# A change to a kernel

A Trainium2 kernel in raw Bass. Each change is traced through the code before it is run; then its result is given, and at the end why.

## The kernel

This version passes the check below. Parts that the changes do not touch are left out, as marked.

~~~python
from contextlib import ExitStack
import concourse.bass as bass
from concourse import mybir
F32 = mybir.dt.float32
I32 = mybir.dt.int32
U8 = mybir.dt.uint8
F8 = mybir.dt.float8e4
BF16 = mybir.dt.bfloat16
ALU = mybir.AluOpType
ACT = mybir.ActivationFunctionType
AX = mybir.AxisListType
def gnn_two_layers(nc, x, src, dst, ea3, ea64, wk_d, root_d, gamma0, beta0,
                   w1_d, b1_d, w2_d, b2_d, gamma1, beta1, out):
    P = 128
    N, C = x.shape
    E = src.shape[0]
    NK = wk_d.shape[0]
    HID = w1_d.shape[1]
    D = ea3.shape[1]
    SLOTS = 4
    CH = 8
    T = -(-E // (P * CH * SLOTS)) * CH * SLOTS
    NCH = T // CH
    AHEAD = SLOTS
    STEP = 2
    IDXS = STEP * CH
    GATHERED = CH * 16
    WIN = 12
    KIN = NK + 1
    ZW = KIN * WIN
    RW = CH * WIN
    NR = -(-(N + WIN) // RW)
    NPAD = NR * RW
    PN = 125
    NT = N // PN
    TPB = 7
    NB = -(-NT // TPB)
    FULL = E // P
    REST = E - FULL * P
    BLK = -(-T // P)
    LASTROWS = FULL - (BLK - 1) * P
    TB = T - (BLK - 1) * P
    PAIRS = NT * WIN
    NA = -(-(N + WIN) // 4) * 4
    MB = 2
    AB = 4 * PN
    NAB = -(-N // AB)
    SPLIT = 3
    HIGH_BITS = -0x0F0F0F10
    COUNT_SCALE = 512.0
    NOWHERE = -8192.0
    MAGIC = 12582912.0
    EPS = 1e-5
# ... lines 54 to 56 left out
    with ctx:
        def sb(name, shape, dt=F32):
            return ctx.enter_context(nc.sbuf_tensor(name, shape, dt))
        def sem(name):
            return ctx.enter_context(nc.semaphore(name))
# ... lines 62 to 78 left out
        lead = NT * NA // 4 - ends[-1]
# ... lines 80 to 89 left out
        whot = sb("whot", [P, 2, CH, ZW])
        ohp = sb("ohp", [P, 2, CH, PN], BF16)
        pair = sb("pair", [P, 2, CH, PAIRS], BF16)
        rows = sb("rows", [P, SLOTS, CH, P])
        z_sb = sb("z_sb", [P, 2, CH, KIN, WIN])
        agg = sb("agg", [P, 2, NPAD])
# ... lines 96 to 100 left out
        ident = sb("ident", [P, P])
        ones = sb("ones", [P, P])
        iota_i = sb("iota_i", [P, PAIRS], I32)
        iota_f = sb("iota_f", [P, RW])
        wk = sb("wk", [C, NK, C])
# ... lines 106 to 117 left out
        inv_cnt = sb("inv_cnt", [PN, NT])
# ... lines 119 to 132 left out
        fb_hot = sb("fb_hot", [P, RW])
# ... lines 134 to 137 left out
        x1_dram = nc.dram_tensor("x1_scratch", (N, C), F32).ap()
        ps = ctx.enter_context(nc.psum_tensor("ps", [P, 8, 512], F32))
        z_ps, t_ps, m_ps = ps[:, 0:2, :], ps[:, 2:4, :], ps[:, 4:4 + MB, :]
# ... lines 141 to 162 left out
        whot_used = sem("whot_used")
        z_done, zsb_ready = sem("z_done"), sem("zsb_ready")
        t_ready, added = sem("t_ready"), sem("added")
        m_ready = sem("m_ready")
        agg_done, adj_kept = sem("agg_done"), sem("adj_kept")
        fb_ea, fb_z, fb_zsb, fb_done = sem("fb_ea"), sem("fb_z"), sem("fb_zsb"), sem("fb_done")
        fb_fetched = [sem("fb0_fetched"), sem("fb1_fetched")]
        fb_idx_ready = [sem("fb0_idx_ready"), sem("fb1_idx_ready")]
        fb_w, fb_t = [sem("fb0_w"), sem("fb1_w")], [sem("fb0_t"), sem("fb1_t")]
        fb_step, fb_added = [sem("fb0_step"), sem("fb1_step")], [sem("fb0_added"), sem("fb1_added")]
        turned0 = sem("turned0")
        h_ready = [sem("h0_ready"), sem("h1_ready")]
        h_summed = [sem("h0_summed"), sem("h1_summed")]
        sq_summed = [sem("sq0_summed"), sem("sq1_summed")]
        sums_ready = [sem("sums0_ready"), sem("sums1_ready")]
        centred = [sem("centred0"), sem("centred1")]
        squared = [sem("squared0"), sem("squared1")]
        vars_ready = [sem("vars0_ready"), sem("vars1_ready")]
        var_ready = [sem("var0_ready"), sem("var1_ready")]
        std_ready = [sem("std0_ready"), sem("std1_ready")]
# ... lines 183 to 185 left out
        ln_var_ready = [sem("ln_var0_ready"), sem("ln_var1_ready")]
        ln_std_ready = [sem("ln_std0_ready"), sem("ln_std1_ready")]
        x1_ready, x1_stored, out_ready, out_stored = (
            sem("x1_ready"), sem("x1_stored"), sem("out_ready"), sem("out_stored"))
        table_ready, adj_summed = sem("table_ready"), sem("adj_summed")
        u_act_ready, u_dve_ready = sem("u_act_ready"), sem("u_dve_ready")
        hid_ps_ready, hid_ready, h1_ps_ready = sem("hid_ps_ready"), sem("hid_ready"), sem("h1_ps_ready")
        dve_step = sem("dve_step")
        block = ctx.enter_context(nc.Block())
        def node_major(a):
            return a.rearrange("(t p) c -> p t c", p=PN)
        def bank_tiles(b):
            return range(b * TPB, min((b + 1) * TPB, NT))
        ea64_full = ea64[0:FULL * P, :].rearrange("(t p) c -> p t c", p=P)
        adj8 = adj[:, :, :].bitcast(F8)
        @block.sync
        def _(sp):
            sp.wait_ge(pads_set, 3)
            def load_rows(tile, d, loaded, per):
                lead = (BLK - 1) * P * P
                view = d if per == 1 else d.rearrange("e d -> (e d)")
                sp.dma_start(tile[:, 0:BLK - 1], view[0:lead * per].rearrange(
                    "(b r k) -> r b k", b=BLK - 1, r=P)).then_inc(loaded, 16)
                sp.dma_start(tile[0:LASTROWS, BLK - 1], view[lead * per:FULL * P * per].rearrange(
                    "(r k) -> r k", r=LASTROWS)).then_inc(loaded, 16)
                sp.dma_start(tile[LASTROWS:LASTROWS + 1, BLK - 1, 0:REST * per],
                             view[FULL * P * per:E * per].rearrange("(r k) -> r k", r=1)).then_inc(loaded, 16)
# ... lines 213 to 216 left out
            sp.dma_start(root[:, :], root_d).then_inc(weights_loaded, 16)
            sp.dma_start(wk[:, :, :], wk_d.rearrange("k i o -> i k o")).then_inc(weights_loaded, 16)
            sp.dma_start(w1[0:C, :], w1_d).then_inc(weights_loaded, 16)
            sp.dma_start(w1[C:P, :], w1_d).then_inc(weights_loaded, 16)
# ... lines 221 to 225 left out
            def load_ea(c, s):
                sp.wait_ge(z_done, c * 2 + 2)
                sp.dma_start(rows[:, s, :, C:P], ea64_full[:, bass.ds(c * CH, CH), :]).then_inc(ea_loaded[s], 16)
            with sp.Fori(0, NCH // SLOTS - 1) as i:
                for s in range(SLOTS):
                    load_ea(i * SLOTS + s, s)
            for s in range(SLOTS - 1):
                load_ea(NCH - SLOTS + s, s)
            sp.wait_ge(z_done, NCH * 2)
            sp.dma_start(rows[0:REST, SLOTS - 1, CH - 1, C:P], ea64[FULL * P:E, :]).then_inc(ea_rest_loaded, 16)
            sp.wait_ge(ea_rest_loaded, 16)
            sp.dma_start(rows[:, SLOTS - 1, 0:CH - 1, C:P], ea64_full[:, FULL - CH + 1:FULL, :]).then_inc(
                ea_loaded[SLOTS - 1], 16)
            sp.wait_ge(flag_ready, 1)
            flag = sp.value_load(missed_any[0:1, 0:1], min_val=0, max_val=1 << 30)
            with sp.If(flag > 0):
                sp.wait_ge(agg_done, 1)
                with sp.Fori(0, FULL) as t:
                    sp.wait_ge(fb_added[0], t * NR + 1)
                    sp.dma_start(rows[:, 0, 0, C:P], ea64[bass.ds(t * P, P), :]).then_inc(fb_ea, 16)
                sp.wait_ge(fb_added[0], FULL * NR + 1)
                sp.dma_start(rows[0:REST, 0, 0, C:P], ea64[FULL * P:E, :]).then_inc(fb_ea, 16)
            for b in range(NB):
                ts = bank_tiles(b)
                sp.wait_ge(out_ready, b + 1)
                sp.dma_start(node_major(out)[:, ts[0]:ts[-1] + 1, :],
                             res[:, ts[0]:ts[-1] + 1, :]).then_inc(out_stored, 16)
            sp.wait_ge(out_stored, 16 * NB)
        @block.gpsimd
        def _(pool):
            nc.gpsimd.memset(ident[:, :], 0.0).then_inc(pool_step, 1)
            nc.gpsimd.iota(iota_i[:, :], pattern=[[1, PAIRS]], base=0, channel_multiplier=0).then_inc(iota_ready, 1)
            pool.wait_ge(pool_step, 1)
# ... lines 259 to 271 left out
            def gather_again(of, layer):
                with pool.Fori(0, T) as t:
                    pool.wait_ge(fb_idx_ready[layer], t + 1)
                    pool.wait_ge(fb_added[layer], t * NR + 1)
                    pool.sem_inc(begun, 1)
                    pool.indirect_dma_start(
                        rows[:, 0, 0, 0:C], None, of,
                        bass.IndirectOffsetOnAxis(ap=fb_idx[:, 0:1], axis=0)).then_inc(fb_fetched[layer], 16)
# ... lines 280 to 290 left out
        def _(pe):
            pe.wait_ge(ident_ready, 1)
            def turn_rows(dstp, rows_of, turned):
                for b in range(BLK):
                    n = P if b < BLK - 1 else TB
                    last = nc.tensor.transpose(dstp[:, b * P:b * P + n], rows_of(b)[0:n, :], ident[0:n, 0:n])
                last.then_inc(turned, 1)
            pe.wait_ge(src_f_ready, 1)
            turn_rows(ps[:, 4, :], lambda b: src_rows_f[:, b, :], src_turned)
# ... lines 300 to 305 left out
            nc.tensor.matmul(ps[:, 4, 0:T], ones[0:1, :], base_f[0:1, 1:T + 1],
                             start=True, stop=True).then_inc(base_spread, 1)
            pe.wait_ge(ea3_loaded, 48)
            for d in range(D):
                turn_rows(ps[:, (0, 1, 7)[d], :], lambda b: ea3_rows[:, b, :, d], ea3_turned)
            pe.wait_ge(missed_ready, 1)
            nc.tensor.matmul(ps[0:1, 5, 0:1], missed_row[:, 0:1], ones[:, 0:1],
                             start=True, stop=True).then_inc(missed_summed, 1)
            pe.wait_ge(x_loaded, 16)
            for g in range(-(-NT // 4)):
# ... lines 316 to 320 left out
                last.then_inc(xt_turned, 1)
            pe.wait_ge(xt_ready, -(-NT // 4))
            pe.wait_ge(basis_in, 1)
            pe.wait_ge(weights_loaded, 96)
# ... lines 325 to 331 left out
            def count_pairs(c, t, par=0):
                if t == 0:
                    pe.wait_ge(oh_ready, c + 1)
                pe.wait_ge(adj_kept, c * CH + (t + 1))
                return nc.tensor.matmul(m_ps[0:PN, t % MB, 0:PAIRS], ohp[:, par, t, :], pair[:, par, t, :],
                                        start=True, stop=True)
            def carry_over(c, t, par):
                at = pe.value_load(bass.AP(turn, offset=c * CH + t, ap=[[T, 1], [1, 1]]))
                nc.tensor.matmul(
                    m_ps[0:PN, (t + 1) % MB, 0:PAIRS].rearrange("p (j w) -> p j w", w=WIN)[:, :, 0],
                    ohp[:, par, t, :],
                    bass.AP(pair, offset=at + (par * CH + t) * PAIRS, ap=[[2 * CH * PAIRS, P], [WIN, NT]]),
                    start=False, stop=True, skip_group_check=True).then_inc(m_ready, 1)
            def sum_ea(par, z_of):
                nc.tensor.matmul(t_ps[0:C, par, RW:2 * RW], ident[:, C:P], z_of[:, :, NK, :],
                                 start=True, stop=True)
            def through_kernel(k, par, z_of):
                return nc.tensor.matmul(t_ps[0:C, par, 0:RW], wk[:, k, :], z_of[0:C, :, k, :],
                                        start=(k == 0), stop=(k == NK - 1))
            def count_edges(par, hot_of):
                return nc.tensor.matmul(t_ps[C:P, par, 0:RW], ones[:, 0:C], hot_of[:, :, NK * WIN:ZW],
                                        start=True, stop=True)
            pe.wait_ge(t_ready, 2)
            count_pairs(0, 0).then_inc(m_ready, 1)
            count_pairs(0, 1)
            def chunk(i, s, first=False):
                c, par = i * SLOTS + s, s % 2
                prev = 1 - par
                z_prev = z_sb[:, prev, :, :, :]
                pe.wait_ge(gathered[s], i * GATHERED + GATHERED)
                pe.wait_ge(ea_loaded[s], i * 16 + 16)
                pe.wait_ge(whot_ready, c + 1)
                for t in range(CH):
                    carry_over(c, t, par)
                    if t + 2 < CH:
                        count_pairs(c, t + 2, par)
                    else:
                        count_pairs(i * SLOTS + (s + 1), t + 2 - CH, prev)
                    half = t // (CH // 2)
                    if t % (CH // 2) == 0:
                        pe.wait_ge(zsb_ready, c * 2 + (half + 1))
                    at = (t % (CH // 2)) * ZW
                    last = nc.tensor.matmul(z_ps[:, half, at:at + ZW], rows[:, s, t, :], whot[:, par, t, :],
                                            start=True, stop=True)
                    if t % (CH // 2) == CH // 2 - 1:
                        last.then_inc(z_done, 1)
                    if not first:
                        if t == 0:
                            pe.wait_ge(added, c * CH)
                            count_edges(prev, whot[:, prev, :, :]).then_inc(whot_used, 1)
                        elif t == 1:
                            pe.wait_ge(zsb_ready, c * 2 + 2)
                            sum_ea(prev, z_prev)
                        if t >= 1:
                            for k in range(max(2 * t - 3, 0), min(2 * t - 1, NK)):
                                last = through_kernel(k, prev, z_prev)
                                if k == NK - 1:
                                    last.then_inc(t_ready, 1)
            for s in range(SLOTS):
                chunk(0, s, first=(s == 0))
            with pe.Fori(1, NCH // SLOTS) as i:
                for s in range(SLOTS):
                    chunk(i, s)
            pe.wait_ge(added, NCH * CH)
            count_edges(1, whot[:, 1, :, :]).then_inc(whot_used, 1)
            pe.wait_ge(zsb_ready, NCH * 2 + 2)
            sum_ea(1, z_sb[:, 1, :, :, :])
            for k in range(NK):
                last = through_kernel(k, 1, z_sb[:, 1, :, :, :])
            last.then_inc(t_ready, 1)
            flag = pe.value_load(missed_any[0:1, 0:1], min_val=0, max_val=1 << 30)
            with pe.If(flag > 0):
                pe.wait_ge(agg_done, 1)
                with pe.Fori(0, T) as t:
                    with pe.Fori(0, NR) as r:
                        n = t * NR + r
                        pe.wait_ge(fb_fetched[0], t * 16 + 16)
                        pe.wait_ge(fb_ea, t * 16 + 16)
                        pe.wait_ge(fb_w[0], n + 1)
                        for half in range(2):
                            last = nc.tensor.matmul(
                                z_ps[:, half, 0:CH // 2 * ZW], rows[:, 0, 0, :],
                                fb_whot[:, half * (CH // 2):(half + 1) * (CH // 2), :, :].rearrange(
                                    "p w k n -> p (w k n)"), start=True, stop=True)
                        last.then_inc(fb_z, 1)
                        pe.wait_ge(fb_zsb, n + 1)
                        count_edges(0, fb_whot[:, :, :, :].rearrange("p w k n -> p w (k n)"))
                        sum_ea(0, z_sb[:, 0, :, :, :])
                        for k in range(NK):
                            last = through_kernel(k, 0, z_sb[:, 0, :, :, :])
                        last.then_inc(fb_t[0], 1)
            pe.wait_ge(agg_done, 2)
            for b in range(NB):
                for j in bank_tiles(b):
                    at = (j % TPB) * (C + 1)
                    last = nc.tensor.transpose(ps[0:PN, b, at:at + C + 1],
                                               agg[0:C + 1, 0, j * PN:(j + 1) * PN], ident[0:C + 1, 0:C + 1])
                last.then_inc(turned0, 1)
            def batch_sums(layer):
                for n, (wait, ready) in enumerate(((h_summed, sums_ready), (sq_summed, vars_ready))):
                    for b in range(NB):
                        pe.wait_ge(wait[layer], b + 1)
                        last = nc.tensor.matmul(ps[0:PN, 6 + n, 0:C], ones[0:PN, 0:PN], bank_sums[:, n, b, :],
                                                start=(b == 0), stop=(b == NB - 1))
                    last.then_inc(ready[layer], 1)
            batch_sums(0)
            def adj_part(b, j):
                return adj8[0:PN, j, b * AB:min((b + 1) * AB, N)]
            def sum_part(b, low):
                return ps[low:low + C, b, 0:min(AB, N - b * AB)]
            for tb in range(NB):
# ... lines 443 to 449 left out
            nc.tensor.matmul(ps[0:1, 7, 0:1], over_row[:, 0:1], ones[0:PN, 0:1],
                             start=False, stop=True).then_inc(over_summed, 1)
            for b in range(NAB):
                for j in range(NT):
                    last = nc.tensor.matmul(sum_part(b, C * (j % 2)), table[:, j, P:P + C], adj_part(b, j),
                                            start=False, stop=(j >= NT - 2), skip_group_check=True)
                last.then_inc(adj_summed, 1)
            pe.wait_ge(over_flag_ready, 1)
            flag1 = pe.value_load(missed_any[0:1, 1:2], min_val=0, max_val=1 << 30)
            with pe.If(flag1 > 0):
                with pe.Fori(0, T) as t:
                    with pe.Fori(0, NR) as r:
                        n = t * NR + r
                        pe.wait_ge(fb_fetched[1], t * 16 + 16)
                        pe.wait_ge(fb_w[1], n + 1)
                        nc.tensor.matmul(ps[0:C, 7, 0:RW], rows[:, 0, 0, 0:C], fb_hot[:, :],
                                         start=True, stop=True).then_inc(fb_t[1], 1)
            def hid_bank(b):
                return (7, 0)[b % 2]
            for b in range(NAB):
                n = min(AB, N - b * AB)
                pe.wait_ge(u_act_ready, b + 1)
                pe.wait_ge(u_dve_ready, b + 1)
                if b >= 2:
                    pe.wait_ge(hid_ready, b - 1)
                nc.tensor.matmul(ps[:, hid_bank(b), 0:n], w1[:, :], u[:, b * AB:b * AB + n],
                                 start=True, stop=True).then_inc(hid_ps_ready, 1)
            for b in range(NB):
                for j in bank_tiles(b):
# ... lines 479 to 484 left out
        def _(act):
            def lay_out(first, to):
                nc.scalar.copy(bass.AP(idx, offset=to, ap=[[AHEAD * CH, P], [1, IDXS]]),
                               src_col[:, bass.ds(first, IDXS)]).then_inc(idx_ready, 1)
            act.wait_ge(src_col_ready, 1)
            for n in range(AHEAD // STEP):
                lay_out(n * IDXS, n * IDXS)
            for g in range(-(-NT // 4)):
                act.wait_ge(xt_turned, g + 1)
                n = min(4, NT - 4 * g) * PN
                nc.scalar.copy(xt[:, 4 * g * PN:4 * g * PN + n], t_ps[0:C, g % 2, 0:n]).then_inc(xt_ready, 1)
            act.wait_ge(xroot_done, 1)
            for b in range(NB):
# ... lines 498 to 502 left out
            def keep_pairs(c, t):
                start = act.value_load(bass.AP(base, offset=c * CH + t, ap=[[T, 1], [1, 1]]))
                act.wait_ge(m_ready, c * CH + (t + 1))
                act.wait_ge(adj_kept, c * CH + (t + MB))
                nc.scalar.copy(bass.AP(adj, offset=start, ap=[[NT * NA, PN], [NA, NT], [1, WIN]]),
                               m_ps[0:PN, t % MB, 0:PAIRS].rearrange("p (j w) -> p j w", w=WIN)
                               ).then_inc(adj_kept, 1)
            def keep_z(c, par, half):
                if half == 0:
                    act.wait_ge(t_ready, c + 1)
                act.wait_ge(z_done, c * 2 + (2 * SLOTS + half + 1))
                n = CH // 2
                nc.scalar.copy(z_sb[:, par, half * n:(half + 1) * n, :, :],
                               z_ps[:, half, 0:n * ZW].rearrange("p (w k n) -> p w k n", w=n, k=KIN)
                               ).then_inc(zsb_ready, 1)
            with nc.Fori(0, NCH // STEP, engines=[act.engine], head_slot={act.engine: 0}) as i:
                for par in range(STEP):
                    c = i * STEP + par
                    for t in range(CH):
                        keep_pairs(c, t)
                        if t % (CH // 2) == CH // 2 - 1:
                            keep_z(c, par, t // (CH // 2))
                lay_out((i * STEP + AHEAD) * CH, (i & 1) * IDXS)
            def copy_fb_idx(layer):
                with act.Fori(0, T) as t:
                    act.wait_ge(fb_added[layer], t * NR + 1)
                    nc.scalar.copy(fb_idx[:, 0:1], src_col[:, bass.ds(t, 1)]).then_inc(fb_idx_ready[layer], 1)
                    if layer == 0:
                        with act.Fori(0, NR) as r:
                            n = t * NR + r
                            act.wait_ge(fb_z, n + 1)
                            for half in range(2):
                                m = CH // 2
                                last = nc.scalar.copy(
                                    z_sb[:, 0, half * m:(half + 1) * m, :, :],
                                    z_ps[:, half, 0:m * ZW].rearrange("p (w k n) -> p w k n", w=m, k=KIN))
                            last.then_inc(fb_zsb, 1)
            flag = act.value_load(missed_any[0:1, 0:1], min_val=0, max_val=1 << 30)
            with act.If(flag > 0):
                act.wait_ge(agg_done, 1)
                copy_fb_idx(0)
            def batch_and_layer_norm(layer):
                for b in range(NB):
                    ts = bank_tiles(b)
                    act.wait_ge(centred[layer], b + 1)
                    nc.scalar.activation(sq[:, ts[0]:ts[-1] + 1, :], h[:, ts[0]:ts[-1] + 1, :],
                                         ACT.Square).then_inc(squared[layer], 1)
                act.wait_ge(var_ready[layer], 1)
                nc.scalar.activation(std[:, :], var[:, :], ACT.Sqrt).then_inc(std_ready[layer], 1)
                if layer == 0:
                    for b in range(NB):
                        ts = bank_tiles(b)
                        act.wait_ge(y_ready, b + 1)
                        nc.scalar.activation(sq[:, ts[0]:ts[-1] + 1, :], h[:, ts[0]:ts[-1] + 1, :],
                                             ACT.Exp).then_inc(exp_ready, 1)
                for b in range(NB):
                    ts = bank_tiles(b)
                    act.wait_ge(ln_centred[layer], b + 1)
                    nc.scalar.activation(sq[:, ts[0]:ts[-1] + 1, :], h[:, ts[0]:ts[-1] + 1, :],
                                         ACT.Square).then_inc(ln_squared[layer], 1)
                act.wait_ge(ln_var_ready[layer], 1)
                nc.scalar.activation(ln_std[:, :], ln_var[:, :], ACT.Sqrt).then_inc(ln_std_ready[layer], 1)
            batch_and_layer_norm(0)
            act.wait_ge(over_flag_ready, 1)
            flag1 = act.value_load(missed_any[0:1, 1:2], min_val=0, max_val=1 << 30)
            with act.If(flag1 > 0):
                act.wait_ge(x1_ready, NB)
                act.dma_start(node_major(x1_dram), x1[:, :, :]).then_inc(x1_stored, 16)
                copy_fb_idx(1)
                act.wait_ge(fb_done, 1)
            for b in range(NAB):
                n = min(AB, N - b * AB)
                act.wait_ge(adj_summed, b + 1)
                nc.scalar.activation(u[C:P, b * AB:b * AB + n], ps[C:P, b, 0:n], ACT.Copy,
                                     scale=COUNT_SCALE).then_inc(u_act_ready, 1)
            for b in range(NAB):
                n = min(AB, N - b * AB)
                act.wait_ge(hid_ps_ready, b + 1)
                nc.scalar.activation(hid[:, b * AB:b * AB + n], ps[:, (7, 0)[b % 2], 0:n], ACT.Relu,
                                     bias=b1[:, 0:1]).then_inc(hid_ready, 1)
            batch_and_layer_norm(1)
        @block.vector
        def _(dve):
            steps = [0]
            def then_wait(instruction):
                steps[0] += 1
                instruction.then_inc(dve_step, 1)
                dve.wait_ge(dve_step, steps[0])
            nc.vector.memset(src_rows[0:TB, BLK - 1, :], 0).then_inc(pads_set, 1)
            nc.vector.memset(dst_rows[0:TB, BLK - 1, :], int(NOWHERE)).then_inc(pads_set, 1)
            nc.vector.memset(ea3_rows[0:TB, BLK - 1, :, :], 0.0).then_inc(pads_set, 1)
            nc.vector.memset(ones[:, :], 1.0).then_inc(ones_ready, 1)
            nc.vector.memset(base_f[0:1, T:T + 1], float(N))
            nc.vector.memset(fb_rel[:, :], 0.0).then_inc(z_done, 2 * SLOTS)
# ... lines 597 to 616 left out
            dve.wait_ge(src_col_ready, 1)
            then_wait(nc.vector.tensor_scalar(srcj[:, :], srcf[:, :], 1.0 / PN, -0.496, ALU.mult, ALU.add))
            then_wait(nc.vector.tensor_scalar(srcj[:, :], srcj[:, :], MAGIC, -MAGIC, ALU.add, ALU.add))
            nc.vector.scalar_tensor_tensor(out=srcp[:, 0:T], in0=srcj[:, :], scalar=-float(PN), in1=srcf[:, :],
                                           op0=ALU.mult, op1=ALU.add)
# ... lines 622 to 624 left out
            then_wait(nc.vector.tensor_tensor(rel[:, 0:T], dst_col[:, :], ps[:, 6, 0:T], ALU.subtract))
            then_wait(nc.vector.scalar_tensor_tensor(out=comb[:, 0:T], in0=srcj[:, :], scalar=float(WIN),
                                                     in1=rel[:, 0:T], op0=ALU.mult, op1=ALU.add))
            then_wait(nc.vector.tensor_scalar(real[:, :], dst_col[:, :], 0.0, None, ALU.is_ge))
            nc.vector.scalar_tensor_tensor(out=missed[:, :], in0=rel[:, 0:T], scalar=0.0, in1=real[:, :],
                                           op0=ALU.is_lt, op1=ALU.mult)
            nc.vector.tensor_tensor(missed2[:, :], dst_col[:, :], ps[:, 4, 0:T], ALU.is_gt)
            then_wait(nc.vector.tensor_tensor(srcf[0:1, :], base_f[0:1, 1:T + 1], base_f[0:1, 0:T], ALU.subtract))
            then_wait(nc.vector.tensor_scalar(turn[0:1, :], srcf[0:1, :], 0.0, float(WIN - 1), ALU.max, ALU.min))
            then_wait(nc.vector.tensor_tensor(missed[:, :], missed[:, :], missed2[:, :], ALU.add))
            nc.vector.tensor_scalar(steps_bad[0:1, :], srcf[0:1, :], 1.0, None, ALU.is_lt)
            then_wait(nc.vector.tensor_scalar(srcf[0:1, :], srcf[0:1, :], float(WIN - 1), None, ALU.is_gt))
            then_wait(nc.vector.tensor_tensor(missed[0:1, :], missed[0:1, :], steps_bad[0:1, :], ALU.add))
            then_wait(nc.vector.tensor_tensor(missed[0:1, :], missed[0:1, :], srcf[0:1, :], ALU.add))
            then_wait(nc.vector.tensor_tensor(missed[0:1, 0:1], missed[0:1, 0:1], base_f[0:1, 0:1], ALU.add))
            nc.vector.reduce_sum(missed_row[:, :], missed[:, :], axis=AX.X).then_inc(missed_ready, 1)
            dve.wait_ge(missed_summed, 1)
# ... lines 642 to 660 left out
            def each(v, n):
                return v.rearrange("p (t a) -> p t a", a=1).to_broadcast([P, v.shape[-1], n])
            def iota_to(n, tiles):
                return iota_ps[:, 0:n].rearrange("p (a w) -> p a w", a=1).to_broadcast([P, tiles, n])
# ... lines 665 to 677 left out
            def build_pairs(c, par, half):
                n = CH // 2
                nc.vector.tensor_tensor(pair[:, par, half * n:(half + 1) * n, :], iota_to(PAIRS, n),
                                        each(comb[:, bass.ds(c * CH + half * n, n)], PAIRS), ALU.is_equal)
            def build_sources(c, par):
                nc.vector.tensor_tensor(ohp[:, par, :, :], iota_to(PN, CH), each(srcp[:, bass.ds(c * CH, CH)], PN),
                                        ALU.is_equal).then_inc(oh_ready, 1)
            def starts_of(c, ts):
                return [dve.value_load(bass.AP(base, offset=c * CH + t, ap=[[T, 1], [1, 1]])) for t in ts]
            def add_windows(c, par, at):
                dve.wait_ge(t_ready, c + 3)
                for t in range(CH):
                    view = bass.AP(agg, offset=at[t], ap=[[2 * NPAD, P], [NPAD, 2], [1, WIN]])
                    dve.wait_ge(added, c * CH + (t + 2 * CH))
                    nc.vector.tensor_tensor(
                        view, view, t_ps[:, par, 0:2 * RW].rearrange("p (a w) -> p a w", a=2)[:, :, t * WIN:(t + 1) * WIN],
                        ALU.add).then_inc(added, 1)
# ... lines 695 to 718 left out
            def all_ranges(t, layer, into, of):
                nc.vector.tensor_copy(fb_rel[:, 0:1], dst_col[:, bass.ds(t, 1)]).then_inc(fb_step[layer], 1)
                with dve.Fori(0, NR) as r:
                    n = t * NR + r
                    dve.wait_ge(fb_step[layer], n + t + 1)
                    one_hot = nc.vector.tensor_scalar(fb_hot[:, :], iota_f[:, :], fb_rel[:, 0:1], None, ALU.is_equal)
                    one_hot.then_inc(fb_step[layer], 1)
                    dve.wait_ge(fb_step[layer], n + t + 2)
                    if layer == 0:
                        for w in range(CH):
                            last = nc.vector.tensor_tensor(
                                fb_whot[:, w, :, :],
                                fb_hot[:, w * WIN:(w + 1) * WIN].rearrange("p (a n) -> p a n", a=1
                                                                           ).to_broadcast([P, KIN, WIN]),
                                basis[:, bass.ds(t, 1), :].rearrange("p a k -> p k a").to_broadcast([P, KIN, WIN]),
                                ALU.mult)
                        last.then_inc(fb_w[0], 1)
                    else:
                        dve.sem_inc(fb_w[1], 1)
                    nc.vector.tensor_scalar(fb_rel[:, 0:1], fb_rel[:, 0:1], float(-RW), None, ALU.add)
                    dve.wait_ge(fb_t[layer], n + 1)
                    view = into(r)
                    nc.vector.tensor_tensor(view, view, of, ALU.add).then_inc(fb_added[layer], 1)
                    dve.wait_ge(fb_added[layer], n + 2)
            flag = dve.value_load(missed_any[0:1, 0:1], min_val=0, max_val=1 << 30)
            with dve.If(flag > 0):
                dve.wait_ge(agg_done, 1)
                nc.vector.memset(agg[:, :, :], 0.0).then_inc(fb_added[0], 1)
                dve.wait_ge(fb_added[0], 1)
                with dve.Fori(0, T) as t:
                    all_ranges(t, 0, lambda r: agg[:, :, bass.ds(r * RW, RW)],
                               t_ps[:, 0, 0:2 * RW].rearrange("p (a w) -> p a w", a=2))
            dve.sem_inc(agg_done, 1)
            def tiles_of(a, b):
                ts = bank_tiles(b)
                return a[:, ts[0]:ts[-1] + 1, :]
            def spread(v, b):
                return v.rearrange("p (a c) -> p a c", a=1).to_broadcast([PN, len(bank_tiles(b)), C])
            def per_node(v, b):
                ts = bank_tiles(b)
                return v[:, ts[0]:ts[-1] + 1].rearrange("p (t a) -> p t a", a=1).to_broadcast([PN, len(ts), C])
            def sum_tiles(of, n, b, done):
                nc.vector.tensor_reduce(bank_sums[:, n, b, :], tiles_of(of, b).rearrange("p t c -> p c t"),
                                        AX.X, ALU.add).then_inc(done, 1)
            def batch_norm(layer, gamma, beta):
                dve.wait_ge(sums_ready[layer], 1)
                then_wait(nc.vector.tensor_scalar(mean[:, :], ps[0:PN, 6, 0:C], 1.0 / N, None, ALU.mult))
                for b in range(NB):
                    nc.vector.tensor_tensor(tiles_of(h, b), tiles_of(h, b), spread(mean[:, :], b),
# ... lines 768 to 774 left out
                dve.wait_ge(std_ready[layer], 1)
                then_wait(nc.vector.reciprocal(std[:, :], std[:, :]))
                then_wait(nc.vector.tensor_tensor(scale[:, :], std[:, :], gamma, ALU.mult))
                for b in range(NB):
                    last = nc.vector.tensor_tensor(tiles_of(h, b), tiles_of(h, b), spread(scale[:, :], b), ALU.mult)
# ... lines 780 to 786 left out
                else:
                    then_wait(last)
            def layer_norm(layer, to, ready):
                for b in range(NB):
                    ts = bank_tiles(b)
                    last = nc.vector.tensor_reduce(ln_sum[:, ts[0]:ts[-1] + 1], tiles_of(h, b), AX.X, ALU.add)
                then_wait(last)
                then_wait(nc.vector.tensor_scalar(ln_mean[:, :], ln_sum[:, :], 1.0 / C, None, ALU.mult))
                for b in range(NB):
                    nc.vector.tensor_tensor(tiles_of(h, b), tiles_of(h, b), per_node(ln_mean, b),
# ... lines 797 to 801 left out
                then_wait(last)
                nc.vector.tensor_scalar(ln_var[:, :], ln_sum[:, :], 1.0 / C, EPS, ALU.mult, ALU.add
                                        ).then_inc(ln_var_ready[layer], 1)
                dve.wait_ge(ln_std_ready[layer], 1)
                then_wait(nc.vector.reciprocal(ln_rstd[:, :], ln_std[:, :]))
                dve.wait_ge(ln_centred[layer], NB)
                for b in range(NB):
                    nc.vector.tensor_tensor(tiles_of(to, b), tiles_of(h, b), per_node(ln_rstd, b),
                                            ALU.mult).then_inc(ready, 1)
            for b in range(NB):
                ts = bank_tiles(b)
                n = len(ts)
                dve.wait_ge(turned0, b + 1)
                turned = ps[0:PN, b, 0:n * (C + 1)].rearrange("p (t c) -> p t c", c=C + 1)
                inv = inv_cnt[:, ts[0]:ts[-1] + 1]
                then_wait(nc.vector.tensor_scalar(inv, turned[:, :, C], 1.0, None, ALU.max))
                then_wait(nc.vector.reciprocal(inv, inv))
                then_wait(nc.vector.tensor_tensor(tiles_of(h, b), turned[:, :, 0:C], per_node(inv_cnt, b), ALU.mult))
                nc.vector.tensor_tensor(tiles_of(h, b), tiles_of(h, b), tiles_of(xroot, b), ALU.add
                                        ).then_inc(h_ready[0], 1)
                dve.wait_ge(h_ready[0], b + 1)
                sum_tiles(h, 0, b, h_summed[0])
            dve.wait_ge(vecs_loaded, 80)
            batch_norm(0, vecs[:, 0, :], vecs[:, 1, :])
            for b in range(NB):
                last = nc.vector.scalar_tensor_tensor(out=tiles_of(x1, b), in0=tiles_of(h, b), scalar=0.0,
                                                      in1=tiles_of(x_nm, b), op0=ALU.max, op1=ALU.add)
# ... lines 829 to 836 left out
            for b in range(NB):
                for part in range(SPLIT):
                    left = x1 if part == 0 else sq
                    kept = tiles_of(table, b)[:, :, part * C:(part + 1) * C]
                    if part < SPLIT - 1:
                        then_wait(nc.vector.tensor_copy(kept, tiles_of(left, b)))
                        then_wait(nc.vector.tensor_tensor(tiles_of(sq, b), tiles_of(left, b), kept, ALU.subtract))
                    else:
                        nc.vector.tensor_copy(kept, tiles_of(left, b)).then_inc(table_ready, 1)
            words = adj[0:PN, :, :].bitcast(I32)
            then_wait(nc.vector.tensor_tensor(over[:, :], words[:, 0, :], words[:, 1, :], ALU.bitwise_or))
            for j in range(2, NT):
                then_wait(nc.vector.tensor_tensor(over[:, :], over[:, :], words[:, j, :], ALU.bitwise_or))
            then_wait(nc.vector.tensor_scalar(over[:, :], over[:, :], HIGH_BITS, None, ALU.bitwise_and))
            then_wait(nc.vector.tensor_scalar(over_f[:, :], over[:, :], 0.0, None, ALU.not_equal))
            nc.vector.reduce_sum(over_row[:, :], over_f[:, :], axis=AX.X).then_inc(over_ready, 1)
            dve.wait_ge(over_summed, 1)
            nc.vector.tensor_copy(missed_any[0:1, 1:2], ps[0:1, 7, 0:1]).then_inc(over_flag_ready, 1)
            dve.wait_ge(over_flag_ready, 1)
            flag1 = dve.value_load(missed_any[0:1, 1:2], min_val=0, max_val=1 << 30)
            with dve.If(flag1 > 0):
                dve.wait_ge(adj_summed, NAB)
                nc.vector.memset(ps[:, 0:NAB, :], 0.0).then_inc(fb_added[1], 1)
                dve.wait_ge(fb_added[1], 1)
                with dve.Fori(0, T) as t:
                    all_ranges(t, 1, lambda r: agg[0:C, 1, bass.ds(r * RW, RW)], ps[0:C, 7, 0:RW])
                dve.sem_inc(fb_done, 1)
            for b in range(NAB):
                n = min(AB, N - b * AB)
                dve.wait_ge(adj_summed, b + 1)
                nc.vector.scalar_tensor_tensor(out=u[0:C, b * AB:b * AB + n], in0=ps[0:C, b, 0:n],
                                               scalar=COUNT_SCALE, in1=agg[0:C, 1, b * AB:b * AB + n],
                                               op0=ALU.mult, op1=ALU.add).then_inc(u_dve_ready, 1)
            for b in range(NB):
                ts = bank_tiles(b)
                dve.wait_ge(h1_ps_ready, b + 1)
                nc.vector.tensor_tensor(tiles_of(h, b),
                                        ps[0:PN, 1 + b, 0:len(ts) * C].rearrange("p (t c) -> p t c", c=C),
                                        spread(vecs[:, 2, :], b), ALU.add).then_inc(h_ready[1], 1)
                dve.wait_ge(h_ready[1], b + 1)
                sum_tiles(h, 0, b, h_summed[1])
# ... lines 878 to 882 left out
_INS = ["x", "src", "dst", "edge_attr_3", "edge_attr_64", "L0_gnn_W", "L0_gnn_root", "L0_gnn_gamma",
        "L0_gnn_beta", "L1_gnn_W1", "L1_gnn_b1", "L1_gnn_W2", "L1_gnn_b2", "L1_gnn_bn_gamma", "L1_gnn_bn_beta"]
def kernel(**inputs):
# ... lines 886 to 890 left out
    for name in _INS:
        a = np.ascontiguousarray(inputs[name])
        arrays[f"in_{name}"] = a
        args.append(nc.dram_tensor(f"in_{name}", a.shape, mybir.dt.from_np(a.dtype), kind="ExternalInput").ap())
    out = nc.dram_tensor("out", inputs["x"].shape, F32, kind="ExternalOutput").ap()
# ... lines 896 to 899 left out
~~~

## The check

Each version is built for the chip and then run in the instruction-level simulator with its race detector on. The run must end, and the outputs must be finite and agree with the reference within bounds. A version can fail by a data race, a semaphore race, a deadlock, NaN or inf, wrong values, a read of memory that it has not written, or a refusal by the build. The simulator fills memory that was never written with NaN and refuses most reads of bytes that still belong to an earlier tile.

## Change 1, to the kernel above

~~~diff
--- before.py
+++ after.py
@@ -35,6 +35,7 @@
     NT = N // PN
     TPB = 7
     NB = -(-NT // TPB)
+    NQ = -(-NT // 4)
     FULL = E // P
     REST = E - FULL * P
     BLK = -(-T // P)
@@ -170,7 +171,8 @@
         fb_idx_ready = [sem("fb0_idx_ready"), sem("fb1_idx_ready")]
         fb_w, fb_t = [sem("fb0_w"), sem("fb1_w")], [sem("fb0_t"), sem("fb1_t")]
         fb_step, fb_added = [sem("fb0_step"), sem("fb1_step")], [sem("fb0_added"), sem("fb1_added")]
-        turned0 = sem("turned0")
+        turned0, counts_turned = sem("turned0"), sem("counts_turned")
+        counts_read, half_kept, halves_added = sem("counts_read"), sem("half_kept"), sem("halves_added")
         h_ready = [sem("h0_ready"), sem("h1_ready")]
         h_summed = [sem("h0_summed"), sem("h1_summed")]
         sq_summed = [sem("sq0_summed"), sem("sq1_summed")]
@@ -192,8 +194,17 @@
         hid_ps_ready, hid_ready, h1_ps_ready = sem("hid_ps_ready"), sem("hid_ready"), sem("h1_ps_ready")
         dve_step = sem("dve_step")
         block = ctx.enter_context(nc.Block())
+        def upper_halves(a):
+            lead = [slice(None)] * (len(a.shape) - 1)
+            return a.bitcast(BF16)[(*lead, slice(1, None, 2))]
         def node_major(a):
             return a.rearrange("(t p) c -> p t c", p=PN)
+        def quad_tiles(b):
+            return range(4 * b, min(4 * b + 4, NT))
+        def halves_of(b):
+            ts = quad_tiles(b)
+            bank, at = (b, 0) if b < NQ - 1 else (7, P)
+            return ps[0:PN, bank, at:at + len(ts) * P].rearrange("p (t a c) -> p t a c", a=2, c=C)
         def bank_tiles(b):
             return range(b * TPB, min((b + 1) * TPB, NT))
         ea64_full = ea64[0:FULL * P, :].rearrange("(t p) c -> p t c", p=P)
@@ -343,21 +354,23 @@
                     bass.AP(pair, offset=at + (par * CH + t) * PAIRS, ap=[[2 * CH * PAIRS, P], [WIN, NT]]),
                     start=False, stop=True, skip_group_check=True).then_inc(m_ready, 1)
             def sum_ea(par, z_of):
-                nc.tensor.matmul(t_ps[0:C, par, RW:2 * RW], ident[:, C:P], z_of[:, :, NK, :],
+                nc.tensor.matmul(t_ps[C:P, par, RW:2 * RW], ident[:, C:P], z_of[:, :, NK, :],
                                  start=True, stop=True)
-            def through_kernel(k, par, z_of):
-                return nc.tensor.matmul(t_ps[0:C, par, 0:RW], wk[:, k, :], z_of[0:C, :, k, :],
-                                        start=(k == 0), stop=(k == NK - 1))
+            def through_kernels(par, z_of, ready):
+                for k in range(NK):
+                    low = C * (k % 2)
+                    last = nc.tensor.matmul(t_ps[low:low + C, par, 0:RW], wk[:, k, :], z_of[0:C, :, k, :],
+                                            start=(k < 2), stop=(k >= NK - 2))
+                last.then_inc(ready, 1)
             def count_edges(par, hot_of):
-                return nc.tensor.matmul(t_ps[C:P, par, 0:RW], ones[:, 0:C], hot_of[:, :, NK * WIN:ZW],
-                                        start=True, stop=True)
+                return nc.tensor.matmul(t_ps[0:C, par, RW:2 * RW], upper_halves(ones[:, 0:C]),
+                                        upper_halves(hot_of)[:, :, NK * WIN:ZW], start=True, stop=True)
             pe.wait_ge(t_ready, 2)
             count_pairs(0, 0).then_inc(m_ready, 1)
             count_pairs(0, 1)
             def chunk(i, s, first=False):
                 c, par = i * SLOTS + s, s % 2
                 prev = 1 - par
-                z_prev = z_sb[:, prev, :, :, :]
                 pe.wait_ge(gathered[s], i * GATHERED + GATHERED)
                 pe.wait_ge(ea_loaded[s], i * 16 + 16)
                 pe.wait_ge(whot_ready, c + 1)
@@ -375,30 +388,20 @@
                                             start=True, stop=True)
                     if t % (CH // 2) == CH // 2 - 1:
                         last.then_inc(z_done, 1)
-                    if not first:
-                        if t == 0:
-                            pe.wait_ge(added, c * CH)
-                            count_edges(prev, whot[:, prev, :, :]).then_inc(whot_used, 1)
-                        elif t == 1:
-                            pe.wait_ge(zsb_ready, c * 2 + 2)
-                            sum_ea(prev, z_prev)
-                        if t >= 1:
-                            for k in range(max(2 * t - 3, 0), min(2 * t - 1, NK)):
-                                last = through_kernel(k, prev, z_prev)
-                                if k == NK - 1:
-                                    last.then_inc(t_ready, 1)
+                    if t == CH // 2 - 1 and not first:
+                        pe.wait_ge(zsb_ready, c * 2 + 2)
+                        sum_ea(prev, z_sb[:, prev, :, :, :])
+                        through_kernels(prev, z_sb[:, prev, :, :, :], t_ready)
+                pe.wait_ge(added, c * CH + CH)
+                count_edges(par, whot[:, par, :, :]).then_inc(whot_used, 1)
             for s in range(SLOTS):
                 chunk(0, s, first=(s == 0))
             with pe.Fori(1, NCH // SLOTS) as i:
                 for s in range(SLOTS):
                     chunk(i, s)
-            pe.wait_ge(added, NCH * CH)
-            count_edges(1, whot[:, 1, :, :]).then_inc(whot_used, 1)
             pe.wait_ge(zsb_ready, NCH * 2 + 2)
             sum_ea(1, z_sb[:, 1, :, :, :])
-            for k in range(NK):
-                last = through_kernel(k, 1, z_sb[:, 1, :, :, :])
-            last.then_inc(t_ready, 1)
+            through_kernels(1, z_sb[:, 1, :, :, :], t_ready)
             flag = pe.value_load(missed_any[0:1, 0:1], min_val=0, max_val=1 << 30)
             with pe.If(flag > 0):
                 pe.wait_ge(agg_done, 1)
@@ -417,16 +420,19 @@
                         pe.wait_ge(fb_zsb, n + 1)
                         count_edges(0, fb_whot[:, :, :, :].rearrange("p w k n -> p w (k n)"))
                         sum_ea(0, z_sb[:, 0, :, :, :])
-                        for k in range(NK):
-                            last = through_kernel(k, 0, z_sb[:, 0, :, :, :])
-                        last.then_inc(fb_t[0], 1)
+                        through_kernels(0, z_sb[:, 0, :, :, :], fb_t[0])
             pe.wait_ge(agg_done, 2)
-            for b in range(NB):
-                for j in bank_tiles(b):
-                    at = (j % TPB) * (C + 1)
-                    last = nc.tensor.transpose(ps[0:PN, b, at:at + C + 1],
-                                               agg[0:C + 1, 0, j * PN:(j + 1) * PN], ident[0:C + 1, 0:C + 1])
+            for b in range(NQ - 1):
+                for j in quad_tiles(b):
+                    last = nc.tensor.transpose(ps[0:PN, b, (j % 4) * P:(j % 4 + 1) * P],
+                                               agg[:, 0, j * PN:(j + 1) * PN], ident[:, :])
                 last.then_inc(turned0, 1)
+                if b == 1:
+                    nc.tensor.transpose(ps[0:PN, 7, P:2 * P], agg[:, 0, (NT - 1) * PN:N], ident[:, :])
+                    for j in range(NT):
+                        last = nc.tensor.transpose(ps[0:PN, 7, j:j + 1], agg[0:1, 1, j * PN:(j + 1) * PN],
+                                                   ident[0:1, 0:1])
+                    last.then_inc(counts_turned, 1)
             def batch_sums(layer):
                 for n, (wait, ready) in enumerate(((h_summed, sums_ready), (sq_summed, vars_ready))):
                     for b in range(NB):
@@ -462,7 +468,7 @@
                         n = t * NR + r
                         pe.wait_ge(fb_fetched[1], t * 16 + 16)
                         pe.wait_ge(fb_w[1], n + 1)
-                        nc.tensor.matmul(ps[0:C, 7, 0:RW], rows[:, 0, 0, 0:C], fb_hot[:, :],
+                        nc.tensor.matmul(ps[C:P, 7, 0:RW], rows[:, 0, 0, 0:C], fb_hot[:, :],
                                          start=True, stop=True).then_inc(fb_t[1], 1)
             def hid_bank(b):
                 return (7, 0)[b % 2]
@@ -515,14 +521,20 @@
                 nc.scalar.copy(z_sb[:, par, half * n:(half + 1) * n, :, :],
                                z_ps[:, half, 0:n * ZW].rearrange("p (w k n) -> p w k n", w=n, k=KIN)
                                ).then_inc(zsb_ready, 1)
-            with nc.Fori(0, NCH // STEP, engines=[act.engine], head_slot={act.engine: 0}) as i:
+            def two_chunks(i, first=False):
                 for par in range(STEP):
                     c = i * STEP + par
                     for t in range(CH):
                         keep_pairs(c, t)
-                        if t % (CH // 2) == CH // 2 - 1:
-                            keep_z(c, par, t // (CH // 2))
+                        if t == 0 and not (first and par == 0):
+                            keep_z(i * STEP + (par - 1), 1 - par, 1)
+                        elif t == CH // 2:
+                            keep_z(c, par, 0)
                 lay_out((i * STEP + AHEAD) * CH, (i & 1) * IDXS)
+            two_chunks(0, first=True)
+            with nc.Fori(1, NCH // STEP, engines=[act.engine], head_slot={act.engine: 0}) as i:
+                two_chunks(i)
+            keep_z(NCH - 1, 1, 1)
             def copy_fb_idx(layer):
                 with act.Fori(0, T) as t:
                     act.wait_ge(fb_added[layer], t * NR + 1)
@@ -541,6 +553,13 @@
             with act.If(flag > 0):
                 act.wait_ge(agg_done, 1)
                 copy_fb_idx(0)
+            for b in range(NQ):
+                ts = quad_tiles(b)
+                if b < NQ - 1:
+                    act.wait_ge(turned0, b + 1)
+                else:
+                    act.wait_ge(counts_read, 1)
+                nc.scalar.copy(h[:, ts[0]:ts[-1] + 1, :], halves_of(b)[:, :, 0, :]).then_inc(half_kept, 1)
             def batch_and_layer_norm(layer):
                 for b in range(NB):
                     ts = bank_tiles(b)
@@ -573,7 +592,7 @@
             for b in range(NAB):
                 n = min(AB, N - b * AB)
                 act.wait_ge(adj_summed, b + 1)
-                nc.scalar.activation(u[C:P, b * AB:b * AB + n], ps[C:P, b, 0:n], ACT.Copy,
+                nc.scalar.activation(u[0:C, b * AB:b * AB + n], ps[0:C, b, 0:n], ACT.Copy,
                                      scale=COUNT_SCALE).then_inc(u_act_ready, 1)
             for b in range(NAB):
                 n = min(AB, N - b * AB)
@@ -808,15 +827,22 @@
                 for b in range(NB):
                     nc.vector.tensor_tensor(tiles_of(to, b), tiles_of(h, b), per_node(ln_rstd, b),
                                             ALU.mult).then_inc(ready, 1)
+            def add_halves(b):
+                ts = quad_tiles(b)
+                dve.wait_ge(half_kept, b + 1)
+                nc.vector.tensor_tensor(h[:, ts[0]:ts[-1] + 1, :], h[:, ts[0]:ts[-1] + 1, :], halves_of(b)[:, :, 1, :],
+                                        ALU.add).then_inc(halves_added, 1)
             for b in range(NB):
                 ts = bank_tiles(b)
-                n = len(ts)
-                dve.wait_ge(turned0, b + 1)
-                turned = ps[0:PN, b, 0:n * (C + 1)].rearrange("p (t c) -> p t c", c=C + 1)
-                inv = inv_cnt[:, ts[0]:ts[-1] + 1]
-                then_wait(nc.vector.tensor_scalar(inv, turned[:, :, C], 1.0, None, ALU.max))
-                then_wait(nc.vector.reciprocal(inv, inv))
-                then_wait(nc.vector.tensor_tensor(tiles_of(h, b), turned[:, :, 0:C], per_node(inv_cnt, b), ALU.mult))
+                for q in range(-(-ts[0] // 4) if b else 0, ts[-1] // 4 + 1):
+                    add_halves(q)
+                if b == 0:
+                    dve.wait_ge(counts_turned, 1)
+                    nc.vector.tensor_scalar(inv_cnt[:, :], ps[0:PN, 7, 0:NT], 1.0, None, ALU.max).then_inc(counts_read, 1)
+                    dve.wait_ge(counts_read, 1)
+                    then_wait(nc.vector.reciprocal(inv_cnt[:, :], inv_cnt[:, :]))
+                dve.wait_ge(halves_added, ts[-1] // 4 + 1)
+                then_wait(nc.vector.tensor_tensor(tiles_of(h, b), tiles_of(h, b), per_node(inv_cnt, b), ALU.mult))
                 nc.vector.tensor_tensor(tiles_of(h, b), tiles_of(h, b), tiles_of(xroot, b), ALU.add
                                         ).then_inc(h_ready[0], 1)
                 dve.wait_ge(h_ready[0], b + 1)
@@ -859,13 +885,13 @@
                 nc.vector.memset(ps[:, 0:NAB, :], 0.0).then_inc(fb_added[1], 1)
                 dve.wait_ge(fb_added[1], 1)
                 with dve.Fori(0, T) as t:
-                    all_ranges(t, 1, lambda r: agg[0:C, 1, bass.ds(r * RW, RW)], ps[0:C, 7, 0:RW])
+                    all_ranges(t, 1, lambda r: agg[C:P, 1, bass.ds(r * RW, RW)], ps[C:P, 7, 0:RW])
                 dve.sem_inc(fb_done, 1)
             for b in range(NAB):
                 n = min(AB, N - b * AB)
                 dve.wait_ge(adj_summed, b + 1)
-                nc.vector.scalar_tensor_tensor(out=u[0:C, b * AB:b * AB + n], in0=ps[0:C, b, 0:n],
-                                               scalar=COUNT_SCALE, in1=agg[0:C, 1, b * AB:b * AB + n],
+                nc.vector.scalar_tensor_tensor(out=u[C:P, b * AB:b * AB + n], in0=ps[C:P, b, 0:n],
+                                               scalar=COUNT_SCALE, in1=agg[C:P, 1, b * AB:b * AB + n],
                                                op0=ALU.mult, op1=ALU.add).then_inc(u_dve_ready, 1)
             for b in range(NB):
                 ts = bank_tiles(b)
~~~

### Trace

1. The hunks, in order:
- NQ is added, with semaphores `counts_turned`, `counts_read`, `half_kept`, `halves_added`.
- `upper_halves`, `quad_tiles` and `halves_of` are added (banks 0..NQ-2, and bank 7 from column P).
- `sum_ea` moves to t_ps[C:P, RW:2RW], `count_edges` to t_ps[0:C, RW:2RW] in bf16, and `through_kernels` splits k by parity over the two halves.
- `chunk` moves `count_edges` to its own end, and the sums to t=3.
- The transposes become four per bank. Counts and the last tile use bank 7.
- The fallback matmul writes ps[C:P, 7].
- ACT's `keep_z` is delayed and its first trip peeled. ACT copies halves into `h`, and writes u[0:C].
- DVE adds halves, reads counts once, and uses u[C:P] and agg[C:P, 1].

2. New bf16 operands. `a.bitcast(BF16)` doubles the last dim: whot's ZW becomes 2·ZW, and slice 1::2 gives ZW elements. On little-endian words these are the high halves, so 1.0 and 0.0 are exact. Stationary and moving operands are both bf16. The fallback passes a contiguous `(k n)` view. DVE writes `whot` before `whot_ready`, c+1, which PE awaits. The values of basis column NK are not printed; they serve as edge counts.

3. PSUM flags in one t_ps bank (C is 64, from `w1[C:P]` and the ident slices). The Trainium skill, PSUM page, says `first_mm` clears the bank on the written quadrants only. In quadrants 0-1 `count_edges` comes first, then k=0 starts and the later even k accumulate. Clearing the count's bits leaves its data. In quadrants 2-3 `sum_ea` is complete before k=1 starts. Does any start fall inside an open group? The k loop is consecutive, and its second start (k=1) is on other quadrants. No sum is lost. Output at partition 64 was already used by the old `count_edges`.

4. Is t_ps free when written? DVE's wait `added, c*CH + (t + 2*CH)` puts the base at 16. Windows of chunk c-2 finish at 16+8(c-1)=8c+8, exactly the new wait `c * CH + CH`. For c=0 this is 8, for c=1 it is 16, for c=2 it is 24 (chunk 0's windows). The sums for chunk c-1, issued in chunk c, need windows c-3, i.e. 8c, already awaited in chunk c-1. DVE reads for c need `t_ready` c+3: the base is 2, and chunk c+1 raises it to c+3. All four regions of the read are written by then, since matmuls complete in order.

5. Could the earlier wait on `added` deadlock? It needs windows c-2, whose t_ready value c+1 arises in chunk c-1. `whot_used` for c waited on the same `added` value before, so a DVE stream that reached it still can. The remaining DVE builds (lines 695-718) are left out. `whot_used` follows all chunk c reads of whot[par], and the total stays NCH.

6. ACT order. keep_pairs(c,0) needs m_ready 8c+1, from carry_over(c-1,7). Then keep_z(c-1, half 1) waits z_done 2(c-1)+10, met at chunk c-1's end. It raises zsb_ready to 2+2(c-1)+2=2c+2, which PE wants at t=3 and again at t=4. Meanwhile keep_pairs(c,1..4) feed count_pairs(c,3..6); half 0 is copied after t=4. Its t_ready c+1 comes from chunk c-1. First trip: keep_z(0,0), then keep_z(0,1) in chunk 1. Last: `keep_z(NCH - 1, 1, 1)` brings 2·NCH+2, awaited by PE's tail. No cycle.

7. `lay_out` now precedes keep_z(half 1) of the odd chunk. Is idx still in use? For i=0, keep_pairs(1,7) waits m_ready 16, i.e. carry_over(1,6), after PE's `gathered[1]`, so the gathers have read idx. Is `rows` free? z matmuls t=6,7 of chunk 1 may still read slot 1 when idx_ready rises. Formerly ACT's z_done wait covered this. Now the Pool gather for chunk 5 needs its own z_done wait. Those lines (259-271) are left out; SP's `load_ea` waits `z_done, c * 2 + 2` for the same slots. This stays open and is not shown as a fault.

8. Transposes. PE waits `agg_done, 2`, so DVE reads of banks 2, 3 are over. zsb_ready 2·NCH+2 covers banks 0, 1. count_pairs(NCH,1) waited adj_kept 8·NCH+2, which is the last keep_pairs, covering 4 and 5. Four tiles of 128 fill one 512-column bank; agg's [128,125] becomes [125,128]. The last quad is written as a single tile at bank 7 columns 128:256, consistent only with NT%4=1. NT is not printed; `halves_of` at P plus four tiles would overflow the bank, so the layout presumes that shape.

9. Bank 7 hand-over. PE writes tile and counts, then `counts_turned`. DVE reads counts, then `counts_read`. ACT's last copy waits for it, and DVE's last add waits `half_kept` NQ. batch_sums writes bank 7 only after `sq_summed`. Reads are never concurrent in one bank. Count columns 0:NT stay below 128. A later transpose's cleared bits do not touch data.

10. Quads against banks of seven. b=0: q 0,1, halves_added 2 covers tiles 0..7. b=1: q 2,3, with tile 7 from quad 1. b=2: q from 4 to ts[-1]//4. Every quad appears once, and each multiply waits `ts[-1] // 4 + 1`. ACT copies into h go to disjoint later quads. `inv_cnt` is complete by then_wait.

11. Layer 1. Edge sums sit in agg[C:P, 1], read by u[C:P]. ACT fills u[0:C] from ps[0:C]. w1 is loaded twice, so u's halves may swap. In the fallback ps is zeroed, and all_ranges adds into agg[C:P, 1] from ps[C:P, 7], matching partitions. agg[:,0]'s halves are summed in h; counts come from agg[0:1, 1].

12. Weighing: no printed line gives a certain fault. The riskiest new access is count_edges into t_ps[0:C, par, RW:2RW], closed by `pe.wait_ge(added, c * CH + CH)`. The residual risk is a data race on `rows` if Pool relied on idx_ready alone, then the unprinted NT and the simulator's view of two interleaved groups. The forecast is a pass.

Verdict before the run: it passes the check (chance of passing: 71 in 100).

### Result

The version passed the check. It also gave the right result on a Trainium2 chip.

## Why change 1 passed

A near version failed with a data race:

~~~text
PsumBankConflict: PSUM bank conflict (core 0): Activation READ(ps) and the earlier PE WRITE(ps) both use PSUM bank 6, partitions 0-31, and nothing orders them: the earlier instruction is PE instruction #1894 and engine Activation is only synchronized with PE instructions through #1893.
Prior Instruction I-1778 :  PE Matmult wait:S[h0_summed]>=1 out=[dt.float32@ps_set+3072:[[4096, 125], [1, 64]]] in=[dt.float32@z_sb_set:[[1728, 125], [1, 64]], dt.float32@ones_set:[[128, 125], [1, 125]]] start_tensor_calc=True stop_tensor_calc=False tile_size=(128, 128) tile_position=(0, 0) 
[cut]
~~~

From that version to this one:

~~~diff
--- before.py
+++ after.py
@@ -173,5 +173,5 @@
         fb_step, fb_added = [sem("fb0_step"), sem("fb1_step")], [sem("fb0_added"), sem("fb1_added")]
         turned0, counts_turned = sem("turned0"), sem("counts_turned")
-        half_kept, halves_added = sem("half_kept"), sem("halves_added")
+        counts_read, half_kept, halves_added = sem("counts_read"), sem("half_kept"), sem("halves_added")
         h_ready = [sem("h0_ready"), sem("h1_ready")]
         h_summed = [sem("h0_summed"), sem("h1_summed")]
@@ -202,4 +202,8 @@
         def quad_tiles(b):
             return range(4 * b, min(4 * b + 4, NT))
+        def halves_of(b):
+            ts = quad_tiles(b)
+            bank, at = (b, 0) if b < NQ - 1 else (7, P)
+            return ps[0:PN, bank, at:at + len(ts) * P].rearrange("p (t a c) -> p t a c", a=2, c=C)
         def bank_tiles(b):
             return range(b * TPB, min((b + 1) * TPB, NT))
@@ -419,5 +423,5 @@
                         through_kernels(0, z_sb[:, 0, :, :, :], fb_t[0])
             pe.wait_ge(agg_done, 2)
-            for b in range(NQ):
+            for b in range(NQ - 1):
                 for j in quad_tiles(b):
                     last = nc.tensor.transpose(ps[0:PN, b, (j % 4) * P:(j % 4 + 1) * P],
@@ -425,4 +429,5 @@
                 last.then_inc(turned0, 1)
                 if b == 1:
+                    nc.tensor.transpose(ps[0:PN, 7, P:2 * P], agg[:, 0, (NT - 1) * PN:N], ident[:, :])
                     for j in range(NT):
                         last = nc.tensor.transpose(ps[0:PN, 7, j:j + 1], agg[0:1, 1, j * PN:(j + 1) * PN],
@@ -551,7 +556,9 @@
             for b in range(NQ):
                 ts = quad_tiles(b)
-                act.wait_ge(turned0, b + 1)
-                nc.scalar.copy(h[:, ts[0]:ts[-1] + 1, :], ps[0:PN, b, 0:len(ts) * P].rearrange(
-                    "p (t a c) -> p t a c", a=2, c=C)[:, :, 0, :]).then_inc(half_kept, 1)
+                if b < NQ - 1:
+                    act.wait_ge(turned0, b + 1)
+                else:
+                    act.wait_ge(counts_read, 1)
+                nc.scalar.copy(h[:, ts[0]:ts[-1] + 1, :], halves_of(b)[:, :, 0, :]).then_inc(half_kept, 1)
             def batch_and_layer_norm(layer):
                 for b in range(NB):
@@ -824,6 +831,5 @@
                 ts = quad_tiles(b)
                 dve.wait_ge(half_kept, b + 1)
-                halves = ps[0:PN, b, 0:len(ts) * P].rearrange("p (t a c) -> p t a c", a=2, c=C)
-                nc.vector.tensor_tensor(h[:, ts[0]:ts[-1] + 1, :], h[:, ts[0]:ts[-1] + 1, :], halves[:, :, 1, :],
+                nc.vector.tensor_tensor(h[:, ts[0]:ts[-1] + 1, :], h[:, ts[0]:ts[-1] + 1, :], halves_of(b)[:, :, 1, :],
                                         ALU.add).then_inc(halves_added, 1)
             for b in range(NB):
@@ -833,5 +839,6 @@
                 if b == 0:
                     dve.wait_ge(counts_turned, 1)
-                    then_wait(nc.vector.tensor_scalar(inv_cnt[:, :], ps[0:PN, 7, 0:NT], 1.0, None, ALU.max))
+                    nc.vector.tensor_scalar(inv_cnt[:, :], ps[0:PN, 7, 0:NT], 1.0, None, ALU.max).then_inc(counts_read, 1)
+                    dve.wait_ge(counts_read, 1)
                     then_wait(nc.vector.reciprocal(inv_cnt[:, :], inv_cnt[:, :]))
                 dve.wait_ge(halves_added, ts[-1] // 4 + 1)
~~~

The tightest place is the last quad's tile. The message's bank 6 makes `NQ` at least 7, and an eighth quad would fall on the counts in bank 7, so `NQ` is 7. The near version transposed quad 6 into `ps[0:PN, b, ...]` with b = 6. `batch_sums(0)` writes that bank, `6 + n` with n = 0, once `h_summed[0]` is 1. DVE reaches that value after adding quads 0 and 1 only (the sum takes tiles 0 to 6). ACT orders its quad 6 copy by `turned0` alone, so the PE Matmult on `S[h0_summed]>=1` at `ps_set+3072` (6 × 512) and that read are unordered.

This version stops at `range(NQ - 1)`, banks 0 to 5, and puts the tile in bank 7, columns 128 to 255. Bank 7 is written by `batch_sums` only after `sq_summed`. By the printed order that needs `sums_ready`, which needs all four `h_summed` steps, and so `half_kept` 7. Where `sq_summed` is raised is left out.

Bank 7 also holds the counts, so `act.wait_ge(counts_read, 1)` keeps ACT's read behind DVE's; without it they could meet (not run). The rule is the message's, and the Trainium skill's PSUM page agrees: two engines must not touch one bank and quadrant together, reads included.

The trace in hindsight. The forecast was right. Step 9 decided it: the `counts_read`, `half_kept` and `sq_summed` chain for bank 7 is as stated. It never asks why the tile left bank 6, where `batch_sums` starts at `h_summed` 1, so the nearest fault went unseen, and step 12 ranks `count_edges` as riskiest instead. The recounts of `added` 8c+8, `z_done` 2c+8, `m_ready` 16 and quads per bank hold. Step 7's doubt about `rows` and `idx_ready` rested on left-out Pool lines; the pass shows no such race in this version. Step 8's presumed shape (`NT` % 4 = 1) is borne out by the pass, not by the message: `NQ` 7 alone allows `NT` 25 to 28, but only one tile of the last quad is transposed, so the other tiles of a longer quad would be missing. The interleaved groups of step 12 built and ran.

To carry over. When results are spread over more PSUM banks, list for each bank the next engine to write it and the earliest semaphore value that lets it start, and check that this value covers every pending read of that bank. When two readers on different engines come to share a bank and quadrant, order those reads too.
